# Routed-token scatter into the per-expert DRAM row buffer: DMA write mode

A Trainium2 kernel in raw Bass, reviewed for correctness before it was run.

## The reference

~~~python
import numpy as np
import jax
import jax.numpy as jnp
def _softmax(x, axis=-1):
    return jax.nn.softmax(x, axis=axis)
def _gelu(x):
    return jax.nn.gelu(x, approximate=True)
def _silu(x):
    return jax.nn.silu(x)
def _sigmoid(x):
    return jax.nn.sigmoid(x)
def _layernorm(x, axis=-1, eps=1e-05):
    m = jnp.mean(x, axis=axis, keepdims=True)
    v = jnp.var(x, axis=axis, keepdims=True)
    return (x - m) / jnp.sqrt(v + eps)
def _scatter_add(tgt, idx, src, axis=0):
    return tgt.at[idx].add(src)
def _segment_sum(src, seg, n):
    return jax.ops.segment_sum(src, seg, n)
kernel_name = 'mk_xattn_ffn_d1_seqx_r4_2ed512'
def setup_inputs(seed: int=0):
    np.random.seed(seed)
    _w = jnp.asarray
    def _rec_inputs():
        import jax
        import jax.numpy as jnp
        _rk = jax.random.key(seed)
        x = 7.22e-05 + 1 * jax.random.normal(jax.random.fold_in(_rk, 1), (128, 128, 256), jnp.float32)
        _lenS = 128 - jax.random.randint(jax.random.fold_in(_rk, 7), (128,), 0, max(1, 128 // 4) + 1, jnp.int32)
        _lenS2 = 128 - jax.random.randint(jax.random.fold_in(_rk, 8), (128,), 0, max(1, 128 // 4) + 1, jnp.int32)
        _ctx_1024P = jax.random.normal(jax.random.fold_in(_rk, 11), (128, 16, 256), jnp.float32)
        _ctx_1024c = jax.random.dirichlet(jax.random.fold_in(_rk, 511), 0.3 * jnp.ones((16,), jnp.float32), (128, 128))
        _ctx_1024t = jnp.einsum('bsk,bkd->bsd', _ctx_1024c, _ctx_1024P)
        _ctx_1024t = _ctx_1024t * jax.lax.rsqrt(jnp.mean(jnp.square(_ctx_1024t)) + 1e-12) * 0.953939
        ctx_1024 = 4.13588e-05 + 0.999923 * (_ctx_1024t + 0.3 * jax.random.normal(jax.random.fold_in(_rk, 611), (128, 128, 256), jnp.float32))
        return (x, ctx_1024)
    x, ctx_1024 = _rec_inputs()
    def _L0_xattn_setup():
        import jax, jax.numpy as jnp
        import numpy as np
        EMB_DIM = 256
        NUM_HEADS = 16
        HEAD_DIM = EMB_DIM // NUM_HEADS
        key = jax.random.key(seed)
        ks = jax.random.split(key, 7)
        B, S, E = (4, 512, EMB_DIM)
        scale = 1.0 / np.sqrt(E)
        return {'q': jax.random.normal(ks[0], (B, S, E), dtype=jnp.float32), 'k': jax.random.normal(ks[1], (B, S, E), dtype=jnp.float32), 'v': jax.random.normal(ks[2], (B, S, E), dtype=jnp.float32), 'Wq': jax.random.normal(ks[3], (E, E), dtype=jnp.float32) * scale, 'Wk': jax.random.normal(ks[4], (E, E), dtype=jnp.float32) * scale, 'Wv': jax.random.normal(ks[5], (E, E), dtype=jnp.float32) * scale, 'Wo': jax.random.normal(ks[6], (E, E), dtype=jnp.float32) * scale}
    _L0_xattn_all = _L0_xattn_setup()
    _L0_xattn_in = {k: v for k, v in _L0_xattn_all.items() if k in ('Wq', 'Wk', 'Wv', 'Wo')}
    del _L0_xattn_all
    def _L0_ffn_setup():
        import jax, jax.numpy as jnp
        import numpy as np
        H_DIM, E_DIM = (256, 128)
        N_SHARED, N_ROUTED, TOP_K = (2, 16, 4)
        B, S = (4, 512)
        key = jax.random.key(seed)
        ks = jax.random.split(key, 6)
        sc = 1.0 / np.sqrt(H_DIM)
        ec = 1.0 / np.sqrt(E_DIM)
        return {'x': jax.random.normal(ks[0], (B, S, H_DIM), dtype=jnp.float32), 'shared_up': jax.random.uniform(ks[1], (N_SHARED, E_DIM, H_DIM), jnp.float32, -sc, sc), 'shared_down': jax.random.uniform(ks[2], (N_SHARED, H_DIM, E_DIM), jnp.float32, -ec, ec), 'routed_up': jax.random.uniform(ks[3], (N_ROUTED, E_DIM, H_DIM), jnp.float32, -sc, sc), 'routed_down': jax.random.uniform(ks[4], (N_ROUTED, H_DIM, E_DIM), jnp.float32, -ec, ec), 'router_w': jax.random.uniform(ks[5], (N_ROUTED, H_DIM), jnp.float32, -sc, sc)}
    _L0_ffn_all = _L0_ffn_setup()
    _L0_ffn_in = {k: v for k, v in _L0_ffn_all.items() if k in ('shared_up', 'shared_down', 'routed_up', 'routed_down', 'router_w')}
    del _L0_ffn_all
    return {'x': x, 'ctx_1024': ctx_1024, 'L0_xattn_Wq': _L0_xattn_in['Wq'], 'L0_xattn_Wk': _L0_xattn_in['Wk'], 'L0_xattn_Wv': _L0_xattn_in['Wv'], 'L0_xattn_Wo': _L0_xattn_in['Wo'], 'L0_ffn_shared_up': _L0_ffn_in['shared_up'], 'L0_ffn_shared_down': _L0_ffn_in['shared_down'], 'L0_ffn_routed_up': _L0_ffn_in['routed_up'], 'L0_ffn_routed_down': _L0_ffn_in['routed_down'], 'L0_ffn_router_w': _L0_ffn_in['router_w']}
def reference(x, ctx_1024, L0_xattn_Wq, L0_xattn_Wk, L0_xattn_Wv, L0_xattn_Wo, L0_ffn_shared_up, L0_ffn_shared_down, L0_ffn_routed_up, L0_ffn_routed_down, L0_ffn_router_w):
    import jax
    import jax.numpy as jnp
    def _L0_xattn_ref(q, k, v, Wq, Wk, Wv, Wo):
        import jax, jax.numpy as jnp
        import numpy as np
        EMB_DIM = 256
        NUM_HEADS = 16
        HEAD_DIM = EMB_DIM // NUM_HEADS
        B, S, E = q.shape
        H, D = (NUM_HEADS, HEAD_DIM)
        qh = (q @ Wq.T).reshape(B, S, H, D).transpose(0, 2, 1, 3)
        kh = (k @ Wk.T).reshape(B, S, H, D).transpose(0, 2, 1, 3)
        vh = (v @ Wv.T).reshape(B, S, H, D).transpose(0, 2, 1, 3)
        scores = jnp.einsum('bhse,bhte->bhst', qh, kh) / jnp.sqrt(jnp.float32(D))
        attn = jax.nn.softmax(scores, axis=-1)
        out = jnp.einsum('bhst,bhtd->bshd', attn, vh).reshape(B, S, E)
        return out @ Wo.T
    def _L0_ffn_ref(x, shared_up, shared_down, routed_up, routed_down, router_w):
        import jax, jax.numpy as jnp
        import numpy as np
        H_DIM, E_DIM = (256, 128)
        N_SHARED, N_ROUTED, TOP_K = (2, 16, 4)
        B, S = (4, 512)
        b, s, h = x.shape
        xt = x.reshape(-1, h)
        up_s = jnp.einsum('th,seh->tse', xt, shared_up)
        shared = jnp.einsum('tse,she->th', jax.nn.gelu(up_s, approximate=False), shared_down)
        probs = jax.nn.softmax(xt @ router_w.T, axis=-1)
        topk_p, topk_i = jax.lax.top_k(probs, TOP_K)
        gate = jnp.zeros_like(probs).at[jnp.arange(xt.shape[0])[:, None], topk_i].add(topk_p)
        up_r = jnp.einsum('th,reh->tre', xt, routed_up)
        act = jax.nn.gelu(up_r, approximate=False) * gate[:, :, None]
        routed = jnp.einsum('tre,rhe->th', act, routed_down)
        return (shared + routed).reshape(b, s, h)
    x = x + _L0_xattn_ref(_layernorm(x, axis=-1), ctx_1024, ctx_1024, L0_xattn_Wq, L0_xattn_Wk, L0_xattn_Wv, L0_xattn_Wo)
    x = x + _L0_ffn_ref(_layernorm(x, axis=-1), L0_ffn_shared_up, L0_ffn_shared_down, L0_ffn_routed_up, L0_ffn_routed_down, L0_ffn_router_w)
    return x
_drawn_inputs = setup_inputs
def setup_inputs(seed=0):
    import zlib
    import numpy as np
    out = dict(_drawn_inputs(seed))
    spreads = {}
    factors = {}
    for name, (base, spread) in spreads.items():
        noise = np.random.default_rng([zlib.crc32(name.encode()), seed]).standard_normal(out[name].shape)
        drawn = base * np.exp(spread * noise) if base else spread * noise
        out[name] = jnp.asarray(drawn.astype(out[name].dtype))
    for name, factor in factors.items():
        out[name] = (out[name] * factor).astype(out[name].dtype)
    return out
~~~

## The kernel before

This version passed the check below.

Parts that the change does not touch are left out, as marked.

~~~python
import concourse.bass as bass
from concourse import mybir
from contextlib import ExitStack
F32 = mybir.dt.float32
F32R = mybir.dt.float32r
BF16 = mybir.dt.bfloat16
I32 = mybir.dt.int32
ALU = mybir.AluOpType
ACT = mybir.ActivationFunctionType
AX = mybir.AxisListType
P = 128
B, S, E = 128, 128, 256
KC = E // P
NH, HD = 16, 16
GT = 4
G = B // GT
T = GT * P
NSH, NRT, TOPK, EH = 2, 16, 4, 128
NX = NSH + NRT
HW = 2 * HD
SCALE = 1.0 / HD ** 0.5
EPS = 1e-5
CAP = B * S
ROWS = NRT * CAP
RT = 512
NT = B * S * TOPK // RT + NRT
NU = NT + G
ATT_BANKS = {"S": [0, 1, 2, 3], "K0": [4], "K1": [6], "Q0": [4], "Q1": [6], "VA": [4], "VB": [6], "PV": [5], "OTR": [7],
             "MT": [5], "OT": [7], "XT": [1, 2], "XT2": [1, 2], "RL": [1], "RK": [1], "OP": [0], "ST": [4, 5, 6, 7]}
FFN_BANKS = {"TR": lambda n: [0, 1], "U": lambda n: [2 + n % 2], "DN": lambda n: [4 + 2 * (n % 2), 5 + 2 * (n % 2)]}
# ... lines 31 to 67 left out
ATT = attention_steps()
FFN = ffn_steps()
UPS = NT + NSH * G
# ... lines 71 to 79 left out
NTH = ordinals()
def program(nc, x, ctx_t, wq, wk, wv, wo, wall_in, rw, out):
    es = ExitStack()
    with es:
        def sem(name):
            return es.enter_context(nc.semaphore(name))
        def sb(name, shape, dt=F32):
            return es.enter_context(nc.sbuf_tensor(name, shape, dt))
        xs = nc.dram_tensor("xs", (ROWS, E), F32).ap()
        ys = nc.dram_tensor("ys", (NT * RT, E), F32).ap()
        x2d = nc.dram_tensor("x2d", (B * S, E), F32).ap()
        yd = nc.dram_tensor("yd", (B * S, E), F32).ap()
        td = nc.dram_tensor("td", (P, 4), I32).ap()
# ... lines 93 to 101 left out
        def sa(name, shape, dt=F32):
            return early.enter_context(nc.sbuf_tensor(name, shape, dt))
# ... lines 104 to 126 left out
        ot = sa("ot", [P, KC, P])
        x2 = [sa(f"xn2_{k}", [P, GT, E]) for k in range(4)]
        t32 = sa("t32", [P, KC, T])
        stage = [sa(f"stage{k}", [P, 1, 2, E]) for k in range(2)]
# ... lines 131 to 143 left out
        def sc(name, shape, dt=F32):
            return late.enter_context(nc.sbuf_tensor(name, shape, dt))
# ... lines 146 to 168 left out
        banks = [es.enter_context(nc.psum_tensor(f"A{b}", [P, 512], F32)) for b in range(8)]
# ... lines 170 to 178 left out
        r_max, r1, r_exp, r_mask, r2, rows_set = sem("r_max"), sem("r1"), sem("r_exp"), sem("r_mask"), sem("r2"), sem("rows_set")
        sent = [sem(f"sent{k}") for k in range(4)]
        stage_in, stage_hi, stage_done = [sem(f"stage_in{k}") for k in range(2)], sem("stage_hi"), sem("stage_done")
        table, table_iota, table_set, table_out, table_in = sem("table"), sem("table_iota"), sem("table_set"), sem("table_out"), sem("table_in")
# ... lines 183 to 209 left out
        def _(sp):
# ... lines 211 to 226 left out
            def LN2(g):
                sp.wait_ge(y_ready, GT * (g + 1))
                sp.dma_start(token_rows(yd, g), xb[g % 4][:, :, :]).then_inc(y_kept[g % 4], 16)
                sp.wait_ge(xn2_ready, GT * (g + 1))
                sp.dma_start(token_rows(x2d, g), x2[g % 4][:, :, :]).then_inc(x2_kept[g % 4], 16)
            def WS(g):
                if g + 2 < NRT:
# ... lines 234 to 248 left out
            for e in range(NRT):
                sp.dma_start(block_rows(xs, e * CAP), x2[3][:, :, :]).then_inc(zeroed, 16)
            run(ATT, {"LN1": LN1, "VB": VB, "LN2": LN2, "WS": WS})
            def load_y(g):
# ... lines 253 to 290 left out
        def _(pe):
# ... lines 292 to 398 left out
            def XT2(g):
                wait_free(pe, 1, "XT2", g)
                wait_free(pe, 2, "XT2", g)
                for i in range(GT):
                    pe.wait_ge(xn2_ready, g * GT + i + 1)
                    for c in range(KC):
                        ins = tr(banks[1 + c][:, i * P:(i + 1) * P], x2[g % 4][:, i, c * P:(c + 1) * P], ident[:, :])
                        if i == GT - 1:
                            ins.then_inc(fill[1 + c], 1)
# ... lines 408 to 541 left out
        def _(dve):
# ... lines 543 to 604 left out
            def OP(n):
                g, i = divmod(n, GT)
                wait_filled(dve, 0, "OP", n)
                v.tensor_tensor(xb[g % 4][:, i, :], banks[0][:, 0:E], xb[g % 4][:, i, :], ALU.add).then_inc(drain[0], 1)
                wait_drained(dve, 0, "OP", n)
                v.bn_stats(st2[:, i, :], xb[g % 4][:, i, :]).then_inc(y_ready, 1)
# ... lines 611 to 623 left out
            def R1(g):
# ... lines 625 to 634 left out
                for i in range(GT):
                    ins = v.max(top[:, i, :], pb[:, i, 0:NRT])
                link(ins)
                link(v.tensor_copy(top[:, :, TOPK:8], pb[:, :, NRT:NRT + TOPK]))
                for i in range(GT):
                    ins = v.match_replace(rest[:, i, :], top[:, i, :], pb[:, i, :], -9.0)
                link(ins)
                v.tensor_scalar(gm[g % 2][:, 0:GT, :], rest[:, :, 0:NRT], 0.0, None, ALU.is_lt).then_inc(r_mask, 1)
            def R2(g):
                done = [6 * g]
                def link(ins):
                    done[0] += 1
                    ins.then_inc(r2, 1)
                    dve.wait_ge(r2, done[0])
                wait_filled(dve, 1, "RK", g)
                rk = banks[1][:, 0:(GT + 1) * NRT].rearrange("p (i r) -> p i r", i=GT + 1)
                link(v.tensor_tensor(key[:, :, :], rk[:, 0:GT, :], base[:, :].unsqueeze(1).broadcast_to([P, GT, NRT]), ALU.add))
                v.tensor_tensor(base[:, :], rk[:, GT, :], base[:, :], ALU.add).then_inc(drain[1], 1)
                link(v.tensor_tensor(key[:, :, :], key[:, :, :], gm[g % 2][:, 0:GT, :], ALU.mult))
                for i in range(GT):
                    ins = v.max(pk[:, i, :], key[:, i, :])
                link(ins)
                v.tensor_scalar(idx[:, g * GT:(g + 1) * GT, :], pk[:, :, 0:TOPK], -1.0, None, ALU.add).then_inc(rows_set, 1)
                v.tensor_copy(keys_of[:, g * GT:(g + 1) * GT, :], pk[:, :, 0:TOPK])
                for i in range(GT):
                    ins = v.tensor_tensor(eq[:, i, :, :], key[:, i:i + 1, :].broadcast_to([P, TOPK, NRT]),
                                          pk[:, i, 0:TOPK].unsqueeze(2).broadcast_to([P, TOPK, NRT]), ALU.is_equal)
                link(ins)
                for i in range(GT):
                    ins = v.tensor_tensor(eq[:, i, :, :], eq[:, i, :, :],
                                          prob[g % 2][:, i:i + 1, 0:NRT].broadcast_to([P, TOPK, NRT]), ALU.mult)
                link(ins)
                link(v.reduce_sum(gw[:, g * GT:(g + 1) * GT, :], eq[:, :, :, :], AX.X))
                wait_drained(dve, 1, "RK", g)
            def WS(g):
                if g < NRT:
                    s = stage[g % 2][:, :, :, :]
                    dve.wait_ge(stage_in[g % 2], 16 * (g // 2 + 1))
                    hi, lo = wall[:, g:g + 1, :, 0, :], wall[:, g:g + 1, :, 1, :]
                    v.tensor_copy(hi, s).then_inc(stage_hi, 1)
                    dve.wait_ge(stage_hi, g + 1)
                    v.tensor_tensor(lo, s, hi.bitcast(F32), ALU.subtract).then_inc(stage_done, 1)
            run(ATT, {"LN1": LN1, "VA": VA, "VB": VB, "S": Sc, "OTR": OTR, "MT": MT, "OP": OP, "LN2": LN2, "RL": RL, "R1": R1,
                      "R2": R2, "WS": WS})
            done = [0]
            def link(ins):
                done[0] += 1
                ins.then_inc(table, 1)
                dve.wait_ge(table, done[0])
            for k in range(4):
                dve.wait_ge(sent[k], 16 * TOPK * B // 4)
                dve.wait_ge(y_kept[k], 16 * (G // 4))
                dve.wait_ge(x2_kept[k], 16 * (G // 4))
            v.memset(cum[0][:, 0:8], 0.0)
            v.memset(cum[1][:, 0:8], 0.0)
            v.memset(dend[:, NRT - 1:NRT], 0.0)
            v.tensor_scalar(low_end[:, :], base0[:, :], -1.0, None, ALU.add)
            link(v.tensor_tensor(cnt[:, :], base[:, :], base0[:, :], ALU.subtract))
            link(v.tensor_scalar(ci[:, :], cnt[:, :], float(RT - 1), None, ALU.add))
            link(v.tensor_scalar(nbi[:, :], ci[:, :], 9, None, ALU.arith_shift_right))
            v.tensor_scalar(hi_end[:, :], base[:, :], -float(RT + 1), None, ALU.add)
            link(v.tensor_copy(cum[0][:, 8:8 + NRT], nbi[:, :]))
            v.tensor_tensor(end[:, :], hi_end[:, :], low_end[:, :], ALU.max)
            v.tensor_scalar(jump[:, :], cum[0][:, 8:8 + NRT], -float(RT), float(CAP), ALU.mult, ALU.add)
            for k, d in enumerate((1, 2, 4, 8)):
                a, b = cum[k % 2], cum[(k + 1) % 2]
                if k == 0:
                    link(v.tensor_tensor(b[:, 8:8 + NRT], a[:, 8:8 + NRT], a[:, 8 - d:8 - d + NRT], ALU.add))
                    v.tensor_tensor(dend[:, 0:NRT - 1], end[:, 1:NRT], end[:, 0:NRT - 1], ALU.subtract)
                else:
                    link(v.tensor_tensor(b[:, 8:8 + NRT], a[:, 8:8 + NRT], a[:, 8 - d:8 - d + NRT], ALU.add))
            wide = [P, 2, NRT]
            def per_expert(a):
                return a.unsqueeze(1).broadcast_to(wide)
            dve.wait_ge(table_iota, 1)
            link(v.tensor_scalar(blk[:, :], row[:, :], cum[0][:, 7 + NRT:8 + NRT], None, ALU.min))
            v.tensor_scalar(row[:, :], blk[:, :], float(RT), -float(RT), ALU.mult, ALU.add)
            link(v.tensor_tensor(past[:, :, :], blk[:, :].unsqueeze(2).broadcast_to(wide), per_expert(cum[0][:, 8:8 + NRT]),
                                 ALU.is_gt))
            v.tensor_tensor(hop[:, :, :], past[:, :, :], per_expert(jump[:, :]), ALU.mult)
            v.reduce_sum(e_of[:, :], past[:, :, :], AX.X)
            link(v.tensor_tensor(hop_end[:, :, :], past[:, :, :], per_expert(dend[:, :]), ALU.mult))
            v.tensor_copy(tab[:, 2:4], e_of[:, :])
            v.reduce_sum(o_of[:, :], hop[:, :, :], AX.X)
            link(v.reduce_sum(l_of[:, :], hop_end[:, :, :], AX.X))
            v.tensor_tensor(o_of[:, :], row[:, :], o_of[:, :], ALU.add)
            link(v.tensor_scalar(l_of[:, :], l_of[:, :], end[:, 0:1], None, ALU.add))
            v.tensor_tensor(tab[:, 0:2], o_of[:, :], l_of[:, :], ALU.min).then_inc(table_set, 1)
            v.tensor_copy(thr[:, 0, :], low_end[:, :])
            v.tensor_copy(thr[:, 1, :], end[:, :])
            v.tensor_scalar(skip[:, :], cum[0][:, 7:7 + NRT], float(RT), None, ALU.mult)
            link(v.tensor_tensor(reach[:, :], jump[:, :], end[:, :], ALU.add))
            v.tensor_tensor(first[:, :], skip[:, :], base0[:, :], ALU.subtract)
            link(v.tensor_tensor(reach[:, :], low_end[:, :], reach[:, :], ALU.subtract))
            link(v.tensor_scalar(step[:, 1, :], reach[:, :], float(CAP - RT), None, ALU.add))
            v.tensor_copy(step[:, 0, 0:1], first[:, 0:1])
            link(v.tensor_tensor(last[:, :], first[:, :], step[:, 1, :], ALU.add))
            link(v.tensor_tensor(step[:, 0, 1:NRT], first[:, 1:NRT], last[:, 0:NRT - 1], ALU.subtract))
            def IX(g):
                cols = keys_of[:, g * GT:(g + 1) * GT, :].rearrange("p i k -> p (i k)")
                wide = [P, GT * TOPK, 2 * NRT]
                def all_keys(a):
                    return a[:, :, :].rearrange("p s e -> p (s e)").unsqueeze(1).broadcast_to(wide)
                link(v.tensor_tensor(over[:, :, :], cols.unsqueeze(2).broadcast_to(wide), all_keys(thr), ALU.is_gt))
                link(v.tensor_tensor(over[:, :, :], over[:, :, :], all_keys(step), ALU.mult))
                link(v.reduce_sum(shift[:, :], over[:, :, :], AX.X))
                v.tensor_tensor(idx[:, g * GT:(g + 1) * GT, :].rearrange("p i k -> p (i k)"), cols, shift[:, :], ALU.add)\
                    .then_inc(idx_set, 1)
            def TR(t):
                for c in range(KC if t < NT else 0):
                    dve.wait_ge(x_hi, KC * t + c + 1)
                    v.tensor_tensor(xl[t % 2][:, c, :], banks[c][:, :], xh[t % 2][:, c, :].bitcast(F32), ALU.subtract)\
                        .then_inc(drain[c], 1)
            def U(r):
                if r < NT:
                    wait_drained(dve, 2 + r % 2, "U", r)
                    v.tensor_copy(hh[:, r % 4, :], act[:, r % 4, :]).then_inc(h_hi, 1)
            def DN(t):
                if t < NT:
                    b = FFN_BANKS["DN"](t)[1]
                    wait_filled(dve, b, "DN", t)
                    wait(dve, kept[t % 2], 16 * (t // 2))
                    v.tensor_copy(yo[t % 2][:, 2:4, :].rearrange("p q e -> p (q e)"), banks[b][:, :]).then_inc(drain[b], 1)
            def SUM(g):
                p = g % 2
                dve.wait_ge(yr_in[p], 16 * (g // 2 + 1))
                wait(dve, stored[p], 16 * (g // 2))
                own = FFN_BANKS["DN"](NT + g)
                def part(i):
                    return banks[own[i // 2]][:, (i % 2) * E:(i % 2 + 1) * E]
                for k, b in enumerate(own):
                    wait_filled(dve, b, "DN", NT + g)
                    v.tensor_tensor(banks[b][:, :], banks[b][:, :], yr[p][:, 2 * k:2 * k + 2, :].rearrange("p q e -> p (q e)"),
                                    ALU.add).then_inc(add_done, 1)
                for k in range(TOPK):
                    dve.wait_ge(got[p], 16 * GT * TOPK * (g // 2 + 1))
                    for i in range(GT):
                        before = i // 2 if k == 0 else 2 + (k - 1) * GT + i
                        dve.wait_ge(add_done, 16 * g + before + 1)
                        out_ = part(i) if k < TOPK - 1 else ob[p][:, i, :]
                        ins = v.scalar_tensor_tensor(out_, gb[p][:, i, k, :], gw[:, g * GT + i, k:k + 1], part(i),
                                                     ALU.mult, ALU.add)
                        if k == TOPK - 1 and i % 2 == 1:
                            ins.then_inc(drain[own[i // 2]], 1)
                        else:
                            ins.then_inc(add_done, 1)
            run(FFN, {"TR": TR, "U": U, "DN": DN, "IX": IX, "SUM": SUM})
        @block.gpsimd
        def _(pool):
            q = nc.gpsimd
            q.memset(ident[:, :], 0.0).then_inc(pool_set, 1)
            q.memset(lower[:, :], 1.0).then_inc(pool_set, 1)
            q.memset(sel32[:, :, :], 0.0).then_inc(pool_set, 1)
            q.iota(base0[:, :], pattern=[[CAP, NRT]], base=1, channel_multiplier=0,
                   allow_small_or_imprecise_dtypes=True).then_inc(pool_set, 1)
            pool.wait_ge(pool_set, 4)
            q.affine_select(out=ident[:, :], in_=ident[:, :], compare_op=ALU.not_equal, fill=1.0,
                            base=0, pattern=[[-1, P]], channel_multiplier=1).then_inc(const_pool, 1)
            q.affine_select(out=lower[:, :], in_=lower[:, :], compare_op=ALU.is_gt, fill=0.0,
                            base=0, pattern=[[1, P]], channel_multiplier=-1).then_inc(const_pool, 1)
            for k in range(8):
                q.affine_select(out=sel32[:, :, :], in_=sel32[:, :, :], compare_op=ALU.not_equal, fill=-1.0,
                                base=-(32 * (k // 2) + 4 * (k % 2)), pattern=[[-1, 4], [0, P]], channel_multiplier=1)\
                    .then_inc(pool_set if k < 7 else const_pool, 1)
                if k < 7:
                    pool.wait_ge(pool_set, 5 + k)
            q.memset(x2[3][:, :, :], 0.0).then_inc(zeros_set, 1)
            def LN1(g):
                pool.wait_ge(ln1_mv, g + 1)
                q.tensor_scalar(ve1[:, :], mv1[:, :, 1], EPS, None, ALU.add).then_inc(ln1_ve, 1)
                pool.wait_ge(ln1_ve, g + 1)
                q.tensor_tensor(rs1[:, :], ve1[:, :], neg_half[:, :], ALU.pow).then_inc(ln1_rs, 1)
                pool.wait_ge(ln1_rs, g + 1)
                if g > 0:
                    wait_filled(pool, 1, "XT", g - 1)
                    wait_filled(pool, 2, "XT", g - 1)
                for i in range(GT):
                    q.tensor_scalar(xn[:, i, :], xb[g % 4][:, i, :], mv1[:, i, 0:1], rs1[:, i:i + 1],
                                    ALU.subtract, ALU.mult).then_inc(xn_ready, 1)
            def LN2(g):
                pool.wait_ge(ln2_mv, g + 1)
                q.tensor_scalar(ve2[:, :], mv2[:, :, 1], EPS, None, ALU.add).then_inc(ln2_ve, 1)
                pool.wait_ge(ln2_ve, g + 1)
                q.tensor_tensor(rs2[:, :], ve2[:, :], neg_half[:, :], ALU.pow).then_inc(ln2_rs, 1)
                pool.wait_ge(ln2_rs, g + 1)
                wait(pool, sent[g % 4], 16 * TOPK * GT * (g // 4))
                wait(pool, x2_kept[g % 4], 16 * (g // 4))
                if g == 3:
                    pool.wait_ge(zeroed, 16 * NRT)
                for i in range(GT):
                    q.tensor_scalar(x2[g % 4][:, i, :], xb[g % 4][:, i, :], mv2[:, i, 0:1], rs2[:, i:i + 1],
                                    ALU.subtract, ALU.mult).then_inc(xn2_ready, 1)
            def SC(s):
                n, k = divmod(s, TOPK)
                g, i = divmod(n, GT)
                if s == 0:
                    pool.wait_ge(zeroed, 16 * NRT)
                pool.wait_ge(rows_set, g + 1)
                pool.wait_ge(xn2_ready, GT * (g + 1))
                q.indirect_dma_start(xs, bass.IndirectOffsetOnAxis(ap=idx[:, n, k:k + 1], axis=0),
                                     x2[g % 4][:, i, :], None).then_inc(sent[g % 4], 16)
            pool.wait_ge(const_dve, 3)
            run(ATT, {"LN1": LN1, "LN2": LN2, "SC": SC})
            pool.wait_ge(table, 1)
            q.iota(row[:, :], pattern=[[P, 2]], base=1, channel_multiplier=1,
                   allow_small_or_imprecise_dtypes=True).then_inc(table_iota, 1)
            pool.wait_ge(table_in, 16)
            def WC(t):
                if t >= 3:
                    wait_filled(pool, FFN_BANKS["DN"](t - 3)[1], "DN", t - 3)
                k = 4 * (t % P) + 2 + t // P
                e = pool.value_load(flat[0:1, k:k + 1], min_val=0, max_val=NRT - 1)
                q.tensor_copy(wt[t % 3][:, :, :, :].rearrange("p a b e -> p (a b e)"),
                              wall[:, bass.ds(e, 1), :, :, :].rearrange("p n a b e -> p (n a b e)")).then_inc(wc, 1)
            def U(r):
                if r < NT:
                    pool.wait_ge(h_hi, r + 1)
                    q.tensor_tensor(hl[:, r % 4, :], act[:, r % 4, :], hh[:, r % 4, :].bitcast(F32), ALU.subtract)\
                        .then_inc(h_lo, 1)
                if r >= NT and (r - NT) % NSH == 0:
                    gather((r - NT) // NSH)
            def gather(g):
                p = g % 2
                if g == 0:
                    pool.wait_ge(kept[0], 16 * (NT // 2))
                    pool.wait_ge(kept[1], 16 * (NT // 2))
                if g >= 2:
                    pool.wait_ge(add_done, 16 * (g - 1))
                    for b in FFN_BANKS["DN"](NT + g - 2):
                        wait_drained(pool, b, "DN", NT + g - 2)
                pool.wait_ge(idx_set, g + 1)
                for i in range(GT):
                    for k in range(TOPK):
                        n = g * GT + i
                        q.indirect_dma_start(gb[p][:, i, k, :], None, ys,
                                             bass.IndirectOffsetOnAxis(ap=idx[:, n, k:k + 1], axis=0)).then_inc(got[p], 16)
            run(FFN, {"WC": WC, "U": U})
def laid_out(inputs):
    import numpy as np
    def c(a):
        return np.ascontiguousarray(a)
    def heads(w):
        w = np.asarray(w).reshape(4, 2, 2, HD, E).transpose(1, 0, 2, 3, 4)
        return c(w.reshape(E, E).T)
    up = np.concatenate([np.asarray(inputs["L0_ffn_shared_up"]), np.asarray(inputs["L0_ffn_routed_up"])])
    down = np.concatenate([np.asarray(inputs["L0_ffn_shared_down"]), np.asarray(inputs["L0_ffn_routed_down"])])
    up = up.reshape(NX, EH, KC, P).transpose(3, 0, 2, 1).reshape(P, NX, KC * EH)
    down = down.transpose(2, 0, 1)
    return {
        "wq": heads(inputs["L0_xattn_Wq"]),
        "wk": heads(inputs["L0_xattn_Wk"]),
        "wv": c(np.asarray(inputs["L0_xattn_Wv"]).T),
        "wo": c(np.asarray(inputs["L0_xattn_Wo"]).T),
        "wall": c(np.stack([up, down], axis=2)),
        "rw": c(np.asarray(inputs["L0_ffn_router_w"]).T),
    }
def kernel(**inputs):
    import numpy as np
    import concourse.bacc as bacc
    from concourse.bass_utils import run_bass_kernel_spmd
    nc = bacc.Bacc("TRN2", target_bir_lowering=False, num_devices=1)
    arrays = {"x": np.ascontiguousarray(inputs["x"]),
              "ctx_t": np.ascontiguousarray(np.asarray(inputs["ctx_1024"]).reshape(B * S, E).T)}
    arrays.update(laid_out(inputs))
    args = [nc.dram_tensor(f"in_{k}", a.shape, mybir.dt.from_np(a.dtype), kind="ExternalInput").ap()
            for k, a in arrays.items()]
    out = nc.dram_tensor("out", (B, S, E), F32, kind="ExternalOutput").ap()
    program(nc, *args, out.rearrange("b s e -> (b s) e"))
    r = run_bass_kernel_spmd(nc, [{f"in_{k}": a for k, a in arrays.items()}], core_ids=[0])
    return r.results[0]["out"]
~~~

## The change

The normalised tokens are sent to their experts' regions of `xs` by one indirect DMA per token tile and top-k choice. The change issues these scatters with `compute_op=ALU.add`, so each row is added to what `xs` holds instead of replacing it. The regions start from the zero blocks that SP stores at the beginning, and every (token, expert) pair has its own row, so the sum should equal the token row. Semaphores, indices and the order of issue stay as they were.

~~~diff
--- before.py
+++ after.py
@@ -831,9 +831,9 @@
                     pool.wait_ge(zeroed, 16 * NRT)
                 pool.wait_ge(rows_set, g + 1)
                 pool.wait_ge(xn2_ready, GT * (g + 1))
                 q.indirect_dma_start(xs, bass.IndirectOffsetOnAxis(ap=idx[:, n, k:k + 1], axis=0),
-                                     x2[g % 4][:, i, :], None).then_inc(sent[g % 4], 16)
+                                     x2[g % 4][:, i, :], None, compute_op=ALU.add).then_inc(sent[g % 4], 16)
             pool.wait_ge(const_dve, 3)
             run(ATT, {"LN1": LN1, "LN2": LN2, "SC": SC})
             pool.wait_ge(table, 1)
             q.iota(row[:, :], pattern=[[P, 2]], base=1, channel_multiplier=1,
~~~

## The check

The check is the build for the chip, then a run in the instruction-level simulator with its race detector on. The run must end, and the outputs must be finite and agree with the reference within bounds. The ways it can end:

A. it passes
B. a data race: two accesses to the same memory (SBUF, PSUM or DRAM) that nothing orders, a PSUM bank conflict among them
C. a semaphore race: a wait that different increments can meet, or an increment or clear that is not ordered with a wait and can change what the wait sees
D. deadlock or hang: instructions wait on each other for ever, whether the build finds the cycle, the simulator stops, or the run times out
E. NaN or inf turns up in an output or on the way
F. wrong values: finite, but they differ from the reference by more than the check allows
G. a read of memory that was never written or still holds another tile's data, or an access out of bounds
H. the build refuses the kernel: no space, an operand or instruction that the hardware rules do not allow, or a check of the builder such as low-precision accumulation
I. the chip stops the program with an error

## The review, before the run

**What the change alters.** A plain scatter only writes `xs`. An accumulating scatter also reads every destination row. The DMA page of the Trainium skill says that an accumulate reads its destination and writes it later, so the old contents of `xs` are now an operand. The main question is whether each destination row has been initialised.

**Initial contents of `xs` (least trusted place).** `xs` has `ROWS = NRT * CAP` = 16 × 16384 = 262144 rows. The only initialising store shown is `for e in range(NRT): sp.dma_start(block_rows(xs, e * CAP), x2[3][:, :, :]).then_inc(zeroed, 16)`.
- The source `x2[3]` is `[P, GT, E]`, which is 128 × 4 = 512 rows. Each expert therefore gets rows 0..511 of its 16384 zeroed.
- The waits use `16 * NRT` = 256, exactly these sixteen stores, so that semaphore covers no further zeroing.
- This sufficed for plain writes. `hi_end = base - (RT+1)` and `end = max(hi_end, low_end)` move an expert's last block back so that it ends on a row already written. Only an expert with fewer than 512 rows could read padding.

**Rows the scatter hits.** There are 16384 tokens × 4 choices = 65536 destination rows.
- At most 16 × 512 = 8192 of them can be zeroed rows, so at least 57344 accumulates read DRAM that nothing wrote.
- The mean is 4096 rows per expert. One group of 512 tokens adds about 128 rows per expert, so ranks pass 512 around group 3 or 4 of 32, and earlier for popular experts.
- The simulator holds NaN in unwritten memory, and NaN + x = NaN. The row stays NaN because no later plain write covers it.
- At most 8192 / 4 = 2048 tokens can have all four rows in zeroed space. At least 14336 of 16384 outputs would receive NaN through the FFN, `ys`, the gather and `scalar_tensor_tensor` in `SUM`.

**Zero store against accumulate.** `SC` waits `zeroed >= 16 * NRT` at `s == 0`, on the queue that issues every scatter. The full total of 256 means all sixteen stores have landed. Safe.

**Zero source reuse.** `LN2` for g == 3 waits on `zeroed` before Pool overwrites `x2[3]`. Safe.

**Accumulate against accumulate.** Many scatters are in flight with no order between them. A shared row would lose an addend.
- Each key is `(rank + base) * gm`, with `base` advanced per group and regions `CAP` apart, so every pair has its own row.
- Values stay at or below 262144, below 2^24, so they are exact in fp32.
- The same unordered scatters passed as writes. A detector that treats the added read as covering the whole tensor could still object; that is a small risk.

**Semaphore counts.** Each scatter still adds 16.
- A group adds 16 × GT × TOPK = 256 to `sent[g % 4]`, and eight groups per slot give 2048.
- DVE's final wait, `16 * TOPK * B // 4`, is 2048. `LN2` waits 256 × (g // 4). Both match.

**Source and index lifetime.** `x2[g % 4]` is overwritten only after the `sent` and `x2_kept` waits. `idx` is rewritten in `IX`, after DVE has waited for every `sent`. Neither wait changes.

**Build rules.** The DMA page ties accumulation to the GpSimd queue, and this DMA is issued there. Source and destination are both fp32, so there is no cast. Indirect accumulate-add is a form the page describes.

**Numerics on zeroed rows.** 0 + x is x, so experts' first 512 rows come out right. Finite wrong values would need finite stale contents in the other rows, which the simulator does not supply. Zero-filled DRAM would let this pass, but nothing supports that assumption.

**Failure form.** The root is a read of never-written DRAM. Because that memory is represented by NaN, the likely first symptom is a non-finite value in the scatter, the FFN load or the output. An explicit uninitialised-read report is the alternative.

Chances: A 5%, B 7%, C 1%, D 1%, E 66%, F 3%, G 13%, H 3%, I 1%.

Forecast: E

## The result

The version produced NaN or inf.

~~~text
NonfiniteError: xs has 131072 nan elements, 100%
~~~

## Why

**The cause.** The changed argument is `compute_op=ALU.add` on the scatter in `SC`. It turns a plain write of `xs` into a read, an add and a write. From then on the old contents of every destination row are an operand, and most of those rows were never initialised.

**What is zeroed.** The zeroing loop is `for e in range(NRT): sp.dma_start(block_rows(xs, e * CAP), x2[3][:, :, :]).then_inc(zeroed, 16)`. Its source has 128 × 4 = 512 rows. Sixteen stores cover 16 × 512 = 8192 rows. `xs` has 16 × 16384 = 262144 rows, and the scatters hit 16384 × 4 = 65536 of them.

At least 57344 accumulates therefore read rows that nothing had written. The simulator fills such memory with NaN, and NaN plus a finite value is NaN. The plain scatter overwrote that NaN; the accumulate keeps it.

**How the message comes about.** The message names 131072 elements of `xs`, all NaN.
- One scatter touches 128 × 256 = 32768 elements.
- The whole of `xs` has 262144 × 256 = 67108864 elements.
- One FFN block has `RT` × `E` = 512 × 256 = 131072 elements.

The zero stores have that size too, but they write zeros from `x2[3]` and are unchanged from a version that passed. So the count points to the read of one whole FFN block of `xs`, all of whose rows are NaN.

The table code shows how a block can be wholly NaN. The first block computed for expert 0 has `blk` = 1, so `row` is 512 − 512 = 0 and it starts at row 0. That is zeroed space, and 0 + x is finite. The second has `blk` = 2 and starts at row 512, provided expert 0 has at least 1024 rows; the mean is 4096. Rows 512 to 1023 lie past the zeroed part and were all scattered to, so every element is NaN.

**What is not involved.** The sixteen zero stores are complete before the first scatter, by `pool.wait_ge(zeroed, 16 * NRT)`. The counts on `sent`, the reuse of `x2`, the index arithmetic and the FFN code are unchanged.

**Repair.** No separate repair is shown. The smallest one drops `compute_op=ALU.add`. That gives back the version before the change, which passed. It is a cure: each (token, expert) pair has its own row, so there is nothing to accumulate, and the scatter ceases to read the old contents.

To keep the accumulate, all `CAP` rows of each expert would have to be zeroed. That is 16384 / 512 = 32 stores per expert and 512 in all, with both `zeroed` waits shown raised from 256 to 16 × 512 = 8192. It costs a 256 MiB write and has no use here. Not run.

**What the evidence does not settle.** The message does not name the instruction or the block. The FFN load of `xs` is in lines left out, so the second block of expert 0 is the first that the arithmetic predicts, not one that the run showed.

## On a chip

Yes, unless HBM happened to hold zeros or negligible values in those rows: the DMA page of the Trainium skill says that an accumulate reads its destination, so each scattered row outside the zeroed blocks would become the token's row plus whatever HBM held there. The values would then be wrong, and NaN only if the stale bytes make it so; what HBM holds at the start is not shown and no chip run is shown.

## The review in hindsight

The review was right. The deciding step was to treat the old contents of `xs` as a new operand and count who had set them: 512 zeroed rows per expert against a mean of 4096 scattered ones.

One point stayed open until the message came. The review gave the place as "a non-finite value in the scatter, the FFN load or the output". With the count in the message, the sizes separate the first two: a scatter covers 32768 elements and a block load 131072. The table arithmetic also shows that expert 0's first block is clean and its second, from row 512, can be wholly NaN.

## What to carry to other kernels

When a write becomes an accumulate, its destination becomes an input: list every row it can touch and find the store that initialises each one. A zero fill that was enough as padding for plain writes need not cover the rows an accumulate reads, so compare the two sizes in rows. A count in a tool message, set against the size of each kind of access to the buffer, helps to tell which access raised it.
